# A change to a kernel

A Trainium2 kernel in raw Bass. Each change is traced through the code before it is run; then its result is given, and at the end why.

## The inputs

The reference program's inputs, by name, type and shape:

~~~text
L0_attn_x: float32 [8, 512, 128]
L0_attn_W_qkv: float32 [384, 128]
L0_attn_W_out: float32 [128, 128]
L0_ffn_W_r: float32 [128, 128]
L0_ffn_W_k: float32 [128, 128]
L0_ffn_W_v: float32 [128, 128]
L0_ffn_mu_r: float32 [128]
L0_ffn_mu_k: float32 [128]
~~~

## The kernel

This version passes the check below. Parts that the changes do not touch are left out, as marked.

~~~python
import concourse.bass as bass
from concourse import mybir
from contextlib import ExitStack
B, T, D = 8, 512, 128
H, HD = 16, 8
G = 4
NG = H // G
NB = T // 128
NN = B * NG
PARTS = 3
KR = PARTS * PARTS * HD
KM = KR + PARTS
VW = 32
# ... lines 14 to 27 stand in the diff
        def sb(name, shape, dt=f32):
            return ctx.enter_context(nc.sbuf_tensor(name, shape, dt))
        def sem(name):
            return ctx.enter_context(nc.semaphore(name))
        ident = sb("ident", [128, 128])
        ident_b = sb("ident_b", [128, 128], bf16)
        mask = sb("mask", [128, 128])
# ... lines 35 to 41 stand in the diff
        wo_t = sb("wo_t", [128, 128])
        ffn_t = sb("ffn_t", [128, 3, 128])
        mu = sb("mu", [128, 2])
        mu_rest = sb("mu_rest", [128, 2])
        z_all = sb("z_all", [128, B * NB, 128])
        v_all = sb("v_all", [128, B * NB, 128])
        stats = sb("stats", [128, B * NB, 6])
        mean = sb("mean", [128, B * NB])
        rstd = sb("rstd", [128, B * NB])
# ... lines 51 to 61 stand in the diff
        ka = sb("ka", [KM, NG, G * T], bf16)
        vs = sb("vs", [128, NG, NB, G, VW])
        probs = sb("probs", [128, 2, 10, 512])
        nmax = sb("nmax", [128, 2, G * NB])
        nmax_rest = sb("nmax_rest", [128, G * NB])
        nsplit = sb("nsplit", [128, 2, 128], bf16)
        nmax_t = sb("nmax_t", [PARTS * G * NB, 2, 128], bf16)
        o_raw = sb("o_raw", [128, T])
        den_inv = sb("den_inv", [128, NB, G])
        o_tok = sb("o_tok", [128, NB, H, HD])
        o_t = sb("o_t", [128, T])
        x1 = sb("x1", [128, 2, NB, 128])
# ... lines 74 to 103 stand in the diff
        mid_done = [sem(f"mid_done_{u}") for u in "qk"]
        lo_done = [sem(f"lo_done_{u}") for u in "qk"]
        parked = [[sem(f"parked_{u}{s}") for s in range(2)] for u in "qk"]
        qk_ld = [sem(f"qk_ld{c}") for c in range(NG)]
        max_ld = [sem(f"max_ld{c}") for c in range(NG)]
# ... lines 109 to 122 stand in the diff
                    step(b, c)
            with eng.Fori(1, B - 1) as b:
                for c in range(NG):
                    step(b, c)
            for c in range(NG):
                step(B - 1, c)
        def ahead(b, c, lead):
            bb, cc = b + (c + lead) // NG, (c + lead) % NG
            n = NG * bb + cc
            if isinstance(n, int) and not 0 <= n < NN:
                return None
            return n, bb, cc
# ... lines 135 to 166 stand in the diff
                    n, bb, cc = g
                    if not isinstance(b, int) or b >= 0:
                        sp.wait_ge(S["p2_ready"], 10 * (n - 3))
                    def rows(parts, lo, hi):
                        return parts[bb, cc, lo:hi].rearrange("a (d g) t -> (a d) (g t)", g=G)
                    for r in range(PARTS):
                        at = 24 * r
                        sp.dma_start(ka[at:at + 24, cc, :], rows(k_parts, 0, 3)).then_inc(qk_ld[cc], 16)
                        n1 = 3 - r
                        sp.dma_start(qa[at:at + 8 * n1, cc, :], rows(q_parts, r, 3)).then_inc(qk_ld[cc], 16)
                        if r:
                            sp.dma_start(qa[at + 8 * n1:at + 24, cc, :], rows(q_parts, 0, r)).then_inc(qk_ld[cc], 16)
                g = ahead(b, c, 2)
                if g:
                    n, bb, cc = g
                    sp.wait_ge(S["mt_ready"], n + 1)
                    for p in range(PARTS):
                        sp.dma_start(qa[KR + p:KR + p + 1, cc, :].rearrange("o (x q) -> o x q", q=128),
                                     nmax_t[16 * p:16 * p + 16, cc % 2, :]).then_inc(max_ld[cc], 16)
# ... lines 186 to 226 stand in the diff
                    pe.wait_ge(qk_ld[cc], 16 * 8 * (bb + 1))
                if not (isinstance(n, int) and n == 0 and t < 2):
                    pe.wait_ge(S["p1_reduced"], 6 * n + t - 1)
                i, g0, heads, per = P1[t]
                keys = 128 * (i + 1)
                for h in range(heads):
                    at = 512 * (h // per) + keys * (h % per)
# ... lines 234 to 267 left out
            def av(g, j):
                n, bb, cc = g
# ... lines 270 to 272 left out
                    pe.wait_ge(S["o_ready"], n)
                for h in range(G):
                    mm = pe.matmul(ps_o[32 * h:32 * h + 32, 128 * j:T], vs[:, cc, j, h, :],
# ... lines 276 to 287 stand in the diff
                pe.transpose(ps_m[:, 0:64].bitcast(bf16), nsplit[:, cc % 2, :], ident_b[:, :]).then_inc(S["mt_ps"], 1)
            def o_transposes(g):
                n, bb, cc = g
                pe.wait_ge(S["o_ready"], n + 1)
                for j in range(NB):
                    mm = pe.transpose(ps_m[:, 128 * j:128 * j + 128], o_raw[:, 128 * j:128 * j + 128], ident[:, :])
                mm.then_inc(S["ot_raw_ps"], 1)
            def step(b, c):
                new, scored, mult, maxed, post = (ahead(b, c, k) for k in (4, 2, 1, 3, 0))
# ... lines 297 to 302 left out
                def pv(j):
                    if mult:
# ... lines 305 to 320 stand in the diff
                p1(2)
                p2(4)
# ... lines 323 to 330 stand in the diff
                    mm.then_inc(S["otok_ps"], 1)
                p1(4)
# ... lines 333 to 337 left out
                if post and c == NG - 1:
                    pe.wait_ge(S["ot_ready"], post[1] + 1)
                    for j in range(NB):
                        mm = pe.matmul(ps_m[:, 128 * j:128 * j + 128], o_t[:, 128 * j:128 * j + 128],
                                       wo_t[:, :], start=True, stop=True)
                    mm.then_inc(S["y_ps"], 1)
# ... lines 344 to 417 stand in the diff
                    if not scored:
                        return
                    n, bb, cc = scored
                    for t in range(t0, t1):
                        if t == 0 and not (isinstance(n, int) and n < 2):
                            act.wait_ge(S["av_done"], n - 1)
                        act.wait_ge(S["p2_ready"], 10 * n + t + 1)
                        act.activation(probs[:, cc % 2, t, :], bank[t % 2][:, :], ACT.Exp,
                                       scale=SCALE).then_inc(S["exp_done"], 1)
                exps(0, 7)
                if post and c == NG - 1:
                    act.wait_ge(S["otok_ps"], post[1] + 1)
                    act.wait_ge(S["y_ps"], post[1])
                    copy(o_t[:, :], ps_m[:, :]).then_inc(S["ot_ready"], 1)
                exps(7, 9)
                if mult:
# ... lines 434 to 436 left out
                    copy(o_raw[:, :], ps_o[:, :]).then_inc(S["o_ready"], 1)
                exps(9, 10)
            groups(act, step)
            def root(k):
# ... lines 441 to 488 stand in the diff
                    if not new:
                        return
                    n, bb, cc = new
                    if t == 0 and not (isinstance(n, int) and n < 2):
                        dve.wait_ge(S["ns_ready"], n - 1)
                    dve.wait_ge(S["p1_ready"], 6 * n + t + 1)
                    i, g0, heads, per = P1[t]
                    keys = 128 * (i + 1)
                    src = wide[t % 2][:, 0:512 * (heads // per)].rearrange("p (k n) -> p k n", n=512)[:, :, 0:keys * per]
                    dst = nmax[:, cc % 2, :].rearrange("p (g i) -> p g i", i=NB)[:, g0:g0 + heads, i]
                    if per > 1:
# ... lines 500 to 512 stand in the diff
                    o = ps_m[:, :].rearrange("p (j g w) -> p j g w", j=NB, g=G)
                    dve.wait_ge(S["ot_raw_ps"], n + 1)
                    dve.wait_ge(S["o_normed"], n)
                    dve.wait_ge(S["otok_ps"], bb)
                    dve.reciprocal(den_inv[:, :, :], o[:, :, :, HD]).then_inc(S["den_ready"], 1)
# ... lines 518 to 525 stand in the diff
                        dve.wait_ge(S["z_in"], 16)
                    dve.wait_ge(S["y_ps"], bb + 1)
                    z = z_all[:, bass.ds(bb * NB, NB), :]
                    dve.tensor_tensor(z, ps_m[:, :].rearrange("p (i d) -> p i d", i=NB), z, ALU.add).then_inc(S["z_ready"], 1)
                    dve.wait_ge(S["z_ready"], bb + 1)
                    for j in range(NB):
                        dve.bn_stats(stats[:, bass.ds(bb * NB + j, 1), :].rearrange("p a k -> p (a k)"),
                                     z_all[:, bass.ds(bb * NB + j, 1), :].rearrange("p a d -> p (a d)")).then_inc(S["z_stats"], 1)
            groups(dve, step)
            chain = [0]
            def link(ins):
                chain[0] += 1
                ins.then_inc(S["norm_chain"], 1)
                dve.wait_ge(S["norm_chain"], chain[0])
            def norms(k):
# ... lines 541 to 547 left out
                dve.tensor_tensor(var[:, :], var[:, :], half[:, :], ALU.add).then_inc(S["var_ready"], 1)
                dve.wait_ge(S["std_ready"], k)
                dve.reciprocal(rstd[:, :], std[:, :]).then_inc(S["norm_ready"], 1)
                dve.wait_ge(S["norm_ready"], k)
            dve.wait_ge(S["z_stats"], B * NB)
            norms(1)
            def normalise(n, j, dst):
# ... lines 555 to 594 stand in the diff
        def _(pool):
# ... lines 596 to 613 stand in the diff
                    n, bb, cc = new
                    if not (isinstance(n, int) and n < 4):
                        wait(S["av_done"], n - 3)
                    src = v_all[:, bass.ds(bb * NB, NB), 32 * cc:32 * cc + 32].rearrange("p j (g d) -> p j g d", g=G)
                    pool.tensor_copy(vs[:, cc, :, :, 0:HD], src).then_inc(S["v_slot"], 1)
                if maxed:
                    n, bb, cc = maxed
                    nm, rest_, parts = nmax[:, cc % 2, :], nmax_rest[:, :], nsplit[:, cc % 2, :]
                    wait(S["p1_reduced"], 6 * n + 6)
# ... lines 623 to 631 left out
                if scored:
                    n, bb, cc = scored
# ... lines 634 to 637 left out
                    wait(S["exp_done"], 10 * n + 8)
                    keep_causal(probs[:, cc % 2, 0:8, 0:128])
                    keep_causal(probs[:, cc % 2, 4:8, 384:512])
# ... lines 641 to 658 stand in the diff
    angles = np.outer(np.arange(T, dtype=np.float32), freqs.astype(np.float32)).astype(np.float32)
    d_of_row = np.arange(128) // G % HD
    cos = np.cos(angles).T[d_of_row // 2]
    sin = np.sin(angles).T[d_of_row // 2] * np.where(d_of_row % 2, 1.0, -1.0)[:, None]
    eye = np.eye(128)
    causal = np.triu(np.full((128, 128), NEG), 1)
    return {n: np.ascontiguousarray(a, dtype=np.float32)
            for n, a in (("rope_cos", cos), ("rope_sin", sin), ("eye", eye), ("causal", causal))}
def kernel(L0_attn_x, L0_attn_W_qkv, L0_attn_W_out, L0_ffn_W_r, L0_ffn_W_k, L0_ffn_W_v, L0_ffn_mu_r, L0_ffn_mu_k):
    import numpy as _np
    import concourse.bacc as _bacc
    from concourse import mybir as _mybir
# ... lines 671 to 678 stand in the diff
        args.append(nc.dram_tensor(f"in_{name}", a.shape, _mybir.dt.from_np(a.dtype), kind="ExternalInput").ap())
    for name in ("q_parts", "k_parts"):
        args.append(nc.dram_tensor(name, (B, NG, PARTS, 32, T), _mybir.dt.bfloat16, kind="Internal").ap())
    args.append(nc.dram_tensor("out_0", (B, T, D), _mybir.dt.float32, kind="ExternalOutput").ap())
# ... lines 683 to 685 left out
~~~

## The check

Each version is built for the chip and then run in the instruction-level simulator with its race detector on. The run must end, and the outputs must be finite and agree with the reference within bounds. A version can fail by a data race, a semaphore race, a deadlock, NaN or inf, wrong values, a read of memory that it has not written, or a refusal by the build. The simulator fills memory that was never written with NaN and refuses most reads of bytes that still belong to an earlier tile.

## Change 1, to the kernel above

~~~diff
--- before.py
+++ after.py
@@ -14,14 +14,14 @@
 EPS = 1e-5
 NEG = -3.0e38
 SCALE = float(HD) ** -0.5
-def attention_block(nc, x, w_qkv, w_out, w_r, w_k, w_v, mu_r, mu_k, rope_cos, rope_sin, eye, causal,
+TWO_ONES = 1.0019378662109375
+def attention_block(nc, x, x_t, w_q, w_k, w_v, w_out, w_ffn, mu_r, mu_k, rope_cos, rope_sin, eye, causal,
                     q_parts, k_parts, out):
     f32 = mybir.dt.float32
     bf16 = mybir.dt.bfloat16
     ALU = mybir.AluOpType
     ACT = mybir.ActivationFunctionType
     AX = mybir.AxisListType
-    x_rows = x.rearrange("b (i p) d -> b p i d", p=128)
     out_rows = out.rearrange("b (i p) d -> b p i d", p=128)
     ctx = ExitStack()
     with ctx:
@@ -35,7 +35,6 @@
         mask_b = sb("mask_b", [128, 128], bf16)
         cos = sb("cos", [128, T])
         sin = sb("sin", [128, T])
-        w_rows = sb("w_rows", [128, 7, 128])
         wq_t = sb("wq_t", [128, 2, 128])
         wk_t = sb("wk_t", [128, 2, 128])
         wv_t = sb("wv_t", [128, 128])
@@ -51,11 +50,11 @@
         half = sb("half", [128, B * NB])
         var = sb("var", [128, B * NB])
         std = sb("std", [128, B * NB])
-        x_in = sb("x_in", [128, 2, NB, 128])
+        shift = sb("shift", [128, B * NB])
         xt = sb("xt", [128, 2, T])
         rot_a = sb("rot_a", [128, 2, T])
         rot_b = sb("rot_b", [128, 2, T])
-        rot = sb("rot", [128, 2, T])
+        rot = sb("rot", [128, 2, 2, T])
         rest = sb("rest", [128, 2, T])
         split = sb("split", [128, 2, 2, PARTS, T], bf16)
         qa = sb("qa", [KM, NG, G * T], bf16)
@@ -74,30 +73,28 @@
         x1_t = sb("x1_t", [128, 2, T + 1])
         scaled = sb("scaled", [128, 2, T])
         mixed = sb("mixed", [128, 2, 2, T])
-        k_relu = sb("k_relu", [128, T])
+        k_relu = sb("k_relu", [128, 2, T])
         k_sq = sb("k_sq", [128, 2, T])
-        gate_e = sb("gate_e", [128, T])
-        gate_d = sb("gate_d", [128, T])
-        gate = sb("gate", [128, T])
+        gate = sb("gate", [128, 2, T])
         gated = sb("gated", [128, T])
         bank = [ctx.enter_context(nc.psum_tensor(f"bank{i}", [128, 512], f32)) for i in range(2)]
         wide = [ctx.enter_context(nc.psum_tensor(f"wide{i}", [128, 1024], f32)) for i in range(2)]
         ps_o = ctx.enter_context(nc.psum_tensor("ps_o", [128, 512], f32))
         ps_m = ctx.enter_context(nc.psum_tensor("ps_m", [128, 512], f32))
-        ps_x = ps_m
         ps_qk = [wide[0][:, 0:512], wide[0][:, 512:1024], wide[1][:, 0:512], wide[1][:, 512:1024]]
-        ps_v = ps_o
+        ps_v = [ps_o, ps_m]
+        ps_x1t, ps_fv = bank, [ps_o, ps_m]
+        ps_k, ps_r = [wide[s][:, 0:512] for s in range(2)], [wide[s][:, 512:1024] for s in range(2)]
         S = {n: sem(n) for n in (
-            "weights_in consts_in z_in mu_in fills ident_cast w_ps w_ready mu_ready "
-            "xt_ps xt_ready proj_done q_mul qs_mul k_mul ks_mul q_ps qs_ps k_ps ks_ps "
-            "v_ps v_ready "
+            "weights_in late_weights_in consts_in rope_in z_in mu_in fills ka_ones ident_cast mu_ready "
+            "q_mul qs_mul k_mul ks_mul q_ps qs_ps k_ps ks_ps v_ps v_ready "
             "p1_ready p1_reduced ns_chain ns_ready mt_ps mt_ready "
             "p2_ready exp_done v_slot mask_done av_done o_ready ot_raw_ps den_ready o_normed "
             "otok_ps ot_ready y_ps z_ready z_stats "
-            "norm_chain var_ready std_ready norm_ready x1_ready x1_ps x1t_ready scaled_r scaled_k "
-            "mix_r mix_k kps rps relu_done sq_done exp_gate gate_one gate_inv vps2 gated_done z2_ready "
-            "z2_stats out_ready stored").split()}
-        x_in_ld = [sem(f"x_in_ld{s}") for s in range(2)]
+            "norm_chain var_ready std_ready norm_ready x1_ready x1_kept x1_ps x1t_ready scaled "
+            "mix_r mix_k fk_ps r_ps relu_done sq_done gate_ready fv_ps gated_done z2_ready "
+            "z2_stats shift_ready out_ready out_ready_act stored").split()}
+        xt_ld = [sem(f"xt_ld{s}") for s in range(2)]
         rot_done = [sem(f"rot_done_{u}") for u in "qk"]
         hi_done = [sem(f"hi_done_{u}") for u in "qk"]
         rest_done = [sem(f"rest_done_{u}") for u in "qk"]
@@ -109,14 +106,22 @@
         block = ctx.enter_context(nc.Block())
         mul_of = [S["q_mul"], S["qs_mul"], S["k_mul"], S["ks_mul"]]
         ps_of = [S["q_ps"], S["qs_ps"], S["k_ps"], S["ks_ps"]]
-        def pairs(eng, turn):
-            for s in range(2):
-                turn(s, 0, s, True)
+        def turns(eng, turn, lead):
+            for m in range(-lead, 2):
+                turn(m, m // 2, m % 2)
             with eng.Fori(1, B // 2 - 1) as i:
                 for s in range(2):
-                    turn(2 * i + s, i, s, True)
-            for s in range(2):
-                turn(B - 2 + s, B // 2 - 1, s, s == 0)
+                    turn(2 * i + s, i, s)
+            for m in range(B - 2, B):
+                turn(m, m // 2, m % 2)
+        def batch(m, i, s, lead):
+            n = m + lead
+            if isinstance(n, int) and not 0 <= n < B:
+                return None
+            return n, i + (s + lead) // 2, (s + lead) % 2
+        def after(eng, semaphore, value):
+            if not (isinstance(value, int) and value <= 0):
+                eng.wait_ge(semaphore, value)
         def groups(eng, step):
             for b in (-1, 0):
                 for c in range(NG):
@@ -135,32 +140,38 @@
         P1 = [(3, 0, 2, 1), (3, 2, 2, 1), (2, 0, 2, 1), (2, 2, 2, 1), (1, 0, 4, 2), (0, 0, 4, 4)]
         @block.sync
         def _(sp):
-            sp.dma_start(w_rows[:, 0:3, :], w_qkv.rearrange("(a p) c -> p a c", p=128)).then_inc(S["weights_in"], 16)
+            sp.dma_start(wq_t[:, :, :], w_q).then_inc(S["weights_in"], 16)
+            sp.dma_start(xt[:, 0, :], x_t[:, 0:T]).then_inc(xt_ld[0], 16)
+            sp.dma_start(wk_t[:, :, :], w_k).then_inc(S["weights_in"], 16)
+            sp.dma_start(wv_t[:, :], w_v).then_inc(S["weights_in"], 16)
+            sp.dma_start(cos[:, :], rope_cos).then_inc(S["rope_in"], 16)
+            sp.dma_start(sin[:, :], rope_sin).then_inc(S["rope_in"], 16)
+            sp.dma_start(xt[:, 1, :], x_t[:, T:2 * T]).then_inc(xt_ld[1], 16)
             sp.dma_start(ident[:, :], eye).then_inc(S["consts_in"], 16)
-            for s in range(2):
-                sp.dma_start(x_in[:, s], x_rows[s]).then_inc(x_in_ld[s], 16)
-            for a, w in ((3, w_out), (4, w_r), (5, w_k), (6, w_v)):
-                sp.dma_start(w_rows[:, a, :], w).then_inc(S["weights_in"], 16)
             sp.dma_start(mask[:, :], causal).then_inc(S["consts_in"], 16)
-            sp.dma_start(cos[:, :], rope_cos).then_inc(S["consts_in"], 16)
-            sp.dma_start(sin[:, :], rope_sin).then_inc(S["consts_in"], 16)
+            sp.dma_start(wo_t[:, :], w_out).then_inc(S["late_weights_in"], 16)
+            sp.dma_start(ffn_t[:, :, :], w_ffn).then_inc(S["late_weights_in"], 16)
             sp.dma_start(mu[:, 0:1], mu_r.rearrange("(p a) -> p a", a=1)).then_inc(S["mu_in"], 16)
             sp.dma_start(mu[:, 1:2], mu_k.rearrange("(p a) -> p a", a=1)).then_inc(S["mu_in"], 16)
             sp.dma_start(z_all[:, :, :], x.rearrange("b (i p) d -> p (b i) d", p=128)).then_inc(S["z_in"], 16)
-            def park(n, i, s, more):
-                if more and not (isinstance(n, int) and n >= B - 2):
-                    sp.wait_ge(S["xt_ps"], n + 1)
-                    sp.dma_start(x_in[:, s], x_rows[n + 2]).then_inc(x_in_ld[s], 16)
-                for u, parts in enumerate((q_parts, k_parts)):
-                    sp.wait_ge(lo_done[u], n + 1)
-                    for c in range(NG):
-                        sp.dma_start(parts[n, c].rearrange("a p t -> p a t"),
-                                     split[32 * c:32 * c + 32, u, s]).then_inc(parked[u][s], 16)
-            pairs(sp, park)
+            def park(m, i, s):
+                new, done = batch(m, i, s, 2), batch(m, i, s, 0)
+                if done and new:
+                    n, ii, ss = new
+                    sp.wait_ge(S["v_ps"], n - 1)
+                    sp.dma_start(xt[:, ss, :], x_t[:, bass.ds(n * T, T)]).then_inc(xt_ld[ss], 16)
+                if done:
+                    n, ii, ss = done
+                    for u, parts in enumerate((q_parts, k_parts)):
+                        sp.wait_ge(lo_done[u], n + 1)
+                        for c in range(NG):
+                            sp.dma_start(parts[n, c].rearrange("a p t -> p a t"),
+                                         split[32 * c:32 * c + 32, u, ss]).then_inc(parked[u][ss], 16)
+            turns(sp, park, 1)
             for u in range(2):
                 for s in range(2):
                     sp.wait_ge(parked[u][s], 16 * NG * (B // 2))
-            sp.wait_ge(S["fills"], 4)
+            sp.wait_ge(S["ka_ones"], 1)
             def feed(b, c):
                 g = ahead(b, c, 4)
                 if g:
@@ -186,41 +197,32 @@
             groups(sp, feed)
             with sp.Fori(0, B) as b:
                 sp.wait_ge(S["out_ready"], b + 1)
+                sp.wait_ge(S["out_ready_act"], b + 1)
                 sp.dma_start(out_rows[b], z_all[:, bass.ds(b * NB, NB), :]).then_inc(S["stored"], 16)
             sp.wait_ge(S["stored"], 16 * B)
         @block.tensor
         def _(pe):
-            pe.wait_ge(S["weights_in"], 16 * 5)
-            pe.wait_ge(S["consts_in"], 16 * 4)
-            for a in range(7):
-                mm = pe.transpose((bank[0] if a < 4 else bank[1])[:, 128 * (a % 4):128 * (a % 4) + 128],
-                                  w_rows[:, a, :], ident[:, :])
-            mm.then_inc(S["w_ps"], 1)
-            def x_transposes(n, i, s):
-                pe.wait_ge(x_in_ld[s], 16 * (i + 1))
-                pe.wait_ge(S["xt_ready"], n)
+            pe.wait_ge(S["weights_in"], 16 * 3)
+            def project(m, i, s):
+                new = batch(m, i, s, 1)
+                if not new:
+                    return
+                n, ii, ss = new
+                pe.wait_ge(xt_ld[ss], 16 * (ii + 1))
+                for a, w in enumerate((wq_t[:, 0, :], wq_t[:, 1, :], wk_t[:, 0, :], wk_t[:, 1, :])):
+                    after(pe, mul_of[a], n)
+                    pe.matmul(ps_qk[a], w, xt[:, ss, :], start=True, stop=True).then_inc(ps_of[a], 1)
+                after(pe, S["v_ready"], n - 1)
                 for j in range(NB):
-                    mm = pe.transpose(ps_x[:, 128 * j:128 * j + 128], x_in[:, s, j, :], ident[:, :])
-                mm.then_inc(S["xt_ps"], 1)
-            def project(n, i, s, more):
-                pe.wait_ge(S["xt_ready"], n + 1)
-                for a, w in enumerate((wq_t[:, 0, :], wq_t[:, 1, :], wk_t[:, 0, :], wk_t[:, 1, :])):
-                    pe.wait_ge(mul_of[a], n)
-                    pe.matmul(ps_qk[a], w, xt[:, s, :], start=True, stop=True).then_inc(ps_of[a], 1)
-                    if a == 1 and more:
-                        x_transposes(n + 1, i + s, 1 - s)
-                pe.wait_ge(S["v_ready"], n)
-                for j in range(NB):
-                    mm = pe.matmul(ps_v[:, 128 * j:128 * j + 128], xt[:, s, 128 * j:128 * j + 128],
+                    mm = pe.matmul(ps_v[ss][:, 128 * j:128 * j + 128], xt[:, ss, 128 * j:128 * j + 128],
                                    wv_t[:, :], start=True, stop=True)
                 mm.then_inc(S["v_ps"], 1)
-            x_transposes(0, 0, 0)
-            pe.wait_ge(S["w_ready"], 9)
-            pairs(pe, project)
+            turns(pe, project, 1)
             for m in mul_of:
                 pe.wait_ge(m, B)
             pe.wait_ge(S["v_ready"], B)
             pe.wait_ge(S["ident_cast"], 2)
+            pe.wait_ge(S["late_weights_in"], 32)
             def p1_tile(g, t):
                 n, bb, cc = g
                 if t == 0:
@@ -276,12 +278,6 @@
                                    p_block(cc % 2, h, j), start=(j == 0), stop=(j == NB - 1))
                 if j == NB - 1:
                     mm.then_inc(S["av_done"], 1)
-            def small_bank_free(b, c):
-                g = ahead(b, c, 0)
-                if g:
-                    pe.wait_ge(S["o_normed"], g[0])
-                    if c == 0:
-                        pe.wait_ge(S["z_ready"], g[1])
             def max_transpose(g):
                 n, bb, cc = g
                 pe.wait_ge(S["ns_ready"], n + 1)
@@ -305,16 +301,16 @@
                         av(mult, j)
                 p2(0)
                 p1(0)
-                small_bank_free(b, c)
-                if maxed:
-                    max_transpose(maxed)
                 p2(1)
                 pv(0)
                 p1(1)
                 p2(2)
-                if maxed:
-                    pe.wait_ge(S["mt_ready"], maxed[0] + 1)
                 if post:
+                    after(pe, S["o_normed"], post[0])
+                    last = post[0] + 3
+                    pe.wait_ge(S["mt_ready"], min(last, NN) if isinstance(last, int) else last)
+                    if c == 0:
+                        after(pe, S["z_ready"], post[1])
                     o_transposes(post)
                 p2(3)
                 pv(1)
@@ -323,8 +319,15 @@
                 p1(3)
                 p2(5)
                 pv(2)
+                if post:
+                    pe.wait_ge(S["o_normed"], post[0] + 1)
+                if maxed:
+                    if not post:
+                        after(pe, S["mt_ready"], maxed[0])
+                    max_transpose(maxed)
                 if post and c == NG - 1:
-                    pe.wait_ge(S["o_normed"], post[0] + 1)
+                    if maxed:
+                        pe.wait_ge(S["mt_ready"], maxed[0] + 1)
                     for j in range(NB):
                         mm = pe.transpose(ps_m[:, 128 * j:128 * j + 128],
                                           o_tok[:, j].rearrange("p h d -> p (h d)"), ident[:, :])
@@ -344,74 +347,56 @@
                 p2(9)
             groups(pe, step)
             pe.wait_ge(S["z_ready"], B)
-            def channel_mix(n, i, s, more):
-                xk = wide[s][:, 0:512]
-                rv = wide[s][:, 512:1024]
-                pe.wait_ge(S["x1_ready"], n + 1)
-                pe.wait_ge(S["relu_done"], n)
-                for j in range(NB):
-                    mm = pe.transpose(xk[:, 128 * j:128 * j + 128], x1[:, s, j, :], ident[:, :])
-                mm.then_inc(S["x1_ps"], 1)
-                pe.wait_ge(S["mix_r"], n + 1)
-                pe.wait_ge(S["gated_done"], n)
-                for j in range(NB):
-                    mm = pe.matmul(rv[:, 128 * j:128 * j + 128], mixed[:, s, 0, 128 * j:128 * j + 128],
-                                   ffn_t[:, 0, :], start=True, stop=True)
-                mm.then_inc(S["rps"], 1)
-                pe.wait_ge(S["mix_k"], n + 1)
-                pe.matmul(xk, ffn_t[:, 1, :], mixed[:, s, 1, :], start=True, stop=True).then_inc(S["kps"], 1)
-                pe.wait_ge(S["sq_done"], n + 1)
-                pe.wait_ge(S["exp_gate"], n + 1)
-                for j in range(NB):
-                    mm = pe.matmul(rv[:, 128 * j:128 * j + 128], k_sq[:, s, 128 * j:128 * j + 128],
-                                   ffn_t[:, 2, :], start=True, stop=True)
-                mm.then_inc(S["vps2"], 1)
-            pairs(pe, channel_mix)
+            def channel_mix(m, i, s):
+                new, mid, old = (batch(m, i, s, k) for k in (2, 1, 0))
+                if new:
+                    n, _, ss = new
+                    pe.wait_ge(S["x1_ready"], n + 1)
+                    after(pe, S["x1t_ready"], n - 1)
+                    for j in range(NB):
+                        mm = pe.transpose(ps_x1t[ss][:, 128 * j:128 * j + 128], x1[:, ss, j, :], ident[:, :])
+                    mm.then_inc(S["x1_ps"], 1)
+                if mid:
+                    n, _, ss = mid
+                    pe.wait_ge(S["mix_r"], n + 1)
+                    after(pe, S["gate_ready"], n - 1)
+                    for j in range(NB):
+                        mm = pe.matmul(ps_r[ss][:, 128 * j:128 * j + 128], mixed[:, ss, 0, 128 * j:128 * j + 128],
+                                       ffn_t[:, 0, :], start=True, stop=True)
+                    mm.then_inc(S["r_ps"], 1)
+                    pe.wait_ge(S["mix_k"], n + 1)
+                    after(pe, S["relu_done"], n - 1)
+                    pe.matmul(ps_k[ss], ffn_t[:, 1, :], mixed[:, ss, 1, :], start=True, stop=True).then_inc(S["fk_ps"], 1)
+                if old:
+                    n, _, ss = old
+                    pe.wait_ge(S["sq_done"], n + 1)
+                    after(pe, S["gated_done"], n - 1)
+                    for j in range(NB):
+                        mm = pe.matmul(ps_fv[ss][:, 128 * j:128 * j + 128], k_sq[:, ss, 128 * j:128 * j + 128],
+                                       ffn_t[:, 2, :], start=True, stop=True)
+                    mm.then_inc(S["fv_ps"], 1)
+            turns(pe, channel_mix, 2)
         @block.scalar
         def _(act):
             def copy(dst, src):
                 return act.activation(dst, src, ACT.Copy)
-            act.wait_ge(S["w_ps"], 1)
-            for a, w in ((0, wq_t), (1, wk_t)):
-                src = bank[0][:, 128 * a:128 * a + 128].rearrange("p (c g d) -> p c g d", g=G, d=HD)
-                for c in range(NG):
-                    plain = w[:, 0, 32 * c:32 * c + 32].rearrange("p (d g) -> p g d", g=G)
-                    first = copy(plain, src[:, c])
-                    if c == NG - 1:
-                        first.then_inc(S["w_ready"], 1)
-                    swap = w[:, 1, 32 * c:32 * c + 32].rearrange("p (e f g) -> p g e f", f=2, g=G)
-                    pair = src[:, c].rearrange("p g (e f) -> p g e f", f=2)
-                    for f in range(2):
-                        last = copy(swap[:, :, :, f], pair[:, :, :, 1 - f])
-                        if c == NG - 1:
-                            last.then_inc(S["w_ready"], 1)
-            copy(wv_t[:, :], bank[0][:, 256:384]).then_inc(S["w_ready"], 1)
-            copy(wo_t[:, :], bank[0][:, 384:512]).then_inc(S["w_ready"], 1)
-            copy(ffn_t[:, :, :], bank[1][:, 0:384].rearrange("p (a n) -> p a n", a=3)).then_inc(S["w_ready"], 1)
-            def evacuate_xt(n, i, s):
-                act.wait_ge(S["xt_ps"], n + 1)
-                if not (isinstance(n, int) and n < 2):
-                    act.wait_ge(S["v_ps"], n - 1)
-                copy(xt[:, s, :], ps_x[:, :]).then_inc(S["xt_ready"], 1)
-            def split_parts(n, i, s, more):
+            def split_parts(m, i, s):
+                new, old = batch(m, i, s, 1), batch(m, i, s, 0)
                 for u in range(2):
-                    act.wait_ge(rot_done[u], n + 1)
-                    act.wait_ge(parked[u][s], 16 * NG * i)
-                    copy(split[:, u, s, 0], rot[:, u, :]).then_inc(hi_done[u], 1)
-                    if u == 0 and more:
-                        evacuate_xt_next(n, i, s)
-                for u in range(2):
-                    act.wait_ge(rest_done[u], n + 1)
-                    copy(split[:, u, s, 1], rest[:, u, :]).then_inc(mid_done[u], 1)
-                act.wait_ge(S["v_ps"], n + 1)
-                copy(v_all[:, bass.ds(n * NB, NB), :].rearrange("p i d -> p (i d)"), ps_v[:, :]).then_inc(S["v_ready"], 1)
-            def evacuate_xt_next(n, i, s):
-                act.wait_ge(S["xt_ps"], n + 2)
-                if not (isinstance(n, int) and n < 1):
-                    act.wait_ge(S["v_ps"], n)
-                copy(xt[:, 1 - s, :], ps_x[:, :]).then_inc(S["xt_ready"], 1)
-            evacuate_xt(0, 0, 0)
-            pairs(act, split_parts)
+                    if new:
+                        n, ii, ss = new
+                        act.wait_ge(rot_done[u], n + 1)
+                        after(act, parked[u][ss], 16 * NG * ii)
+                        copy(split[:, u, ss, 0], rot[:, ss, u, :]).then_inc(hi_done[u], 1)
+                    if old:
+                        n, ii, ss = old
+                        act.wait_ge(rest_done[u], n + 1)
+                        copy(split[:, u, ss, 1], rest[:, u, :]).then_inc(mid_done[u], 1)
+                if new:
+                    n, ii, ss = new
+                    act.wait_ge(S["v_ps"], n + 1)
+                    copy(v_all[:, bass.ds(n * NB, NB), :].rearrange("p i d -> p (i d)"), ps_v[ss][:, :]).then_inc(S["v_ready"], 1)
+            turns(act, split_parts, 1)
             def step(b, c):
                 scored, mult, post = (ahead(b, c, k) for k in (2, 1, 0))
                 def exps(t0, t1):
@@ -441,48 +426,65 @@
                 act.wait_ge(S["var_ready"], k)
                 act.activation(std[:, :], var[:, :], ACT.Sqrt).then_inc(S["std_ready"], 1)
             root(1)
-            def mix(n, i, s, more):
-                xk = wide[s][:, 0:512]
-                rv = wide[s][:, 512:1024]
-                act.wait_ge(S["x1_ps"], n + 1)
-                if not (isinstance(n, int) and n < 2):
-                    act.wait_ge(S["mix_k"], n - 1)
-                copy(x1_t[:, s, 1:T + 1], xk).then_inc(S["x1t_ready"], 1)
-                act.wait_ge(S["x1t_ready"], n + 1)
-                act.wait_ge(S["mu_ready"], 1)
-                act.wait_ge(S["mix_r"], n)
-                act.activation(scaled[:, 0, :], x1_t[:, s, 1:T + 1], ACT.Copy, scale=mu[:, 0:1]).then_inc(S["scaled_r"], 1)
-                act.wait_ge(S["rps"], n + 1)
-                act.wait_ge(S["gate_one"], n)
-                act.activation(gate_e[:, :], rv, ACT.Exp, scale=-1.0).then_inc(S["exp_gate"], 1)
-                act.wait_ge(S["kps"], n + 1)
-                act.wait_ge(S["sq_done"], n)
-                act.activation(k_relu[:, :], xk, ACT.Relu).then_inc(S["relu_done"], 1)
-            pairs(act, mix)
+            act.wait_ge(S["mu_in"], 32)
+            def mix(m, i, s):
+                new, mid = (batch(m, i, s, k) for k in (2, 1))
+                if new:
+                    n, _, ss = new
+                    act.wait_ge(S["x1_ps"], n + 1)
+                    after(act, S["mix_k"], n - 1)
+                    copy(x1_t[:, ss, 1:T + 1], ps_x1t[ss][:, :]).then_inc(S["x1t_ready"], 1)
+                if mid:
+                    n, _, ss = mid
+                    act.wait_ge(S["r_ps"], n + 1)
+                    after(act, S["gated_done"], n - 1)
+                    act.activation(gate[:, ss, :], ps_r[ss], ACT.Sigmoid).then_inc(S["gate_ready"], 1)
+                    act.wait_ge(S["fk_ps"], n + 1)
+                    after(act, S["sq_done"], n - 1)
+                    act.activation(k_relu[:, ss, :], ps_k[ss], ACT.Relu).then_inc(S["relu_done"], 1)
+                if new:
+                    act.wait_ge(S["x1t_ready"], new[0] + 1)
+                    for a, name in enumerate(("mix_r", "mix_k")):
+                        after(act, S[name], new[0])
+                        act.activation(scaled[:, a, :], x1_t[:, ss_of(new), 1:T + 1], ACT.Copy,
+                                       scale=mu[:, a:a + 1]).then_inc(S["scaled"], 1)
+            def ss_of(g):
+                return g[2]
+            turns(act, mix, 2)
             root(2)
+            act.wait_ge(S["shift_ready"], 1)
+            with act.Fori(0, B) as b:
+                at = b * NB + 3
+                z = z_all[:, bass.ds(at, 1), :].rearrange("p a d -> p (a d)")
+                act.activation(z, z, ACT.Identity, scale=rstd[:, bass.ds(at, 1)],
+                               bias=shift[:, bass.ds(at, 1)]).then_inc(S["out_ready_act"], 1)
         @block.vector
         def _(dve):
             dve.memset(vs[:, :, :, :, :], 1.0).then_inc(S["fills"], 1)
             dve.memset(x1_t[:, :, 0:1], 0.0).then_inc(S["fills"], 1)
             dve.memset(nsplit[:, :, :], 0.0).then_inc(S["fills"], 1)
-            dve.memset(ka[64:KM, :, :], 1.0).then_inc(S["fills"], 1)
-            dve.wait_ge(S["consts_in"], 16 * 4)
-            dve.wait_ge(S["mu_in"], 32)
+            dve.wait_ge(S["rope_in"], 32)
+            def rotate(m, i, s):
+                new, old = batch(m, i, s, 1), batch(m, i, s, 0)
+                for u in range(2):
+                    if new:
+                        n = new[0]
+                        for a in (2 * u, 2 * u + 1):
+                            dve.wait_ge(ps_of[a], n + 1)
+                            after(dve, rot_done[u], n)
+                            dst, table = ((rot_a, cos), (rot_b, sin))[a % 2]
+                            dve.tensor_tensor(dst[:, u, :], ps_qk[a], table[:, :], ALU.mult).then_inc(mul_of[a], 1)
+                    if old:
+                        n, _, ss = old
+                        dve.wait_ge(hi_done[u], n + 1)
+                        after(dve, lo_done[u], n)
+                        dve.tensor_tensor(rest[:, u, :], rot[:, ss, u, :], split[:, u, ss, 0], ALU.subtract).then_inc(rest_done[u], 1)
+            turns(dve, rotate, 1)
+            dve.wait_ge(S["consts_in"], 32)
             dve.tensor_copy(ident_b[:, :], ident[:, :]).then_inc(S["ident_cast"], 1)
             dve.tensor_copy(mask_b[:, :], mask[:, :]).then_inc(S["ident_cast"], 1)
+            dve.wait_ge(S["mu_in"], 32)
             dve.tensor_scalar(mu_rest[:, :], mu[:, :], -1.0, 1.0, ALU.mult, ALU.add).then_inc(S["mu_ready"], 1)
-            def rotate(n, i, s, more):
-                for a in range(4):
-                    u = a // 2
-                    dve.wait_ge(ps_of[a], n + 1)
-                    dve.wait_ge(rot_done[u], n)
-                    dst, table = ((rot_a, cos), (rot_b, sin))[a % 2]
-                    dve.tensor_tensor(dst[:, u, :], ps_qk[a], table[:, :], ALU.mult).then_inc(mul_of[a], 1)
-                for u in range(2):
-                    dve.wait_ge(hi_done[u], n + 1)
-                    dve.wait_ge(lo_done[u], n)
-                    dve.tensor_tensor(rest[:, u, :], rot[:, u, :], split[:, u, s, 0], ALU.subtract).then_inc(rest_done[u], 1)
-            pairs(dve, rotate)
             def step(b, c):
                 new, maxed, post = (ahead(b, c, k) for k in (4, 3, 0))
                 def reduce(t):
@@ -500,13 +502,6 @@
                         src = wide[t % 2][:, 0:keys * heads].rearrange("p (h m) -> p h m", m=keys)
                     dve.tensor_reduce(dst, src, AX.X, ALU.max, negate=True).then_inc(S["p1_reduced"], 1)
                 reduce(0)
-                if maxed:
-                    n, bb, cc = maxed
-                    dve.wait_ge(S["mt_ps"], n + 1)
-                    if not (isinstance(n, int) and n < 2):
-                        b2, c2 = bb + (cc - 2) // NG, (cc - 2) % NG
-                        dve.wait_ge(max_ld[c2], 16 * PARTS * (b2 + 1))
-                    dve.tensor_copy(nmax_t[:, cc % 2, :], ps_m[0:PARTS * G * NB, 0:64].bitcast(bf16)).then_inc(S["mt_ready"], 1)
                 reduce(1)
                 if post:
                     n, bb, cc = post
@@ -518,8 +513,17 @@
                     dve.wait_ge(S["den_ready"], n + 1)
                     dve.tensor_tensor(o_tok[:, :, G * cc:G * cc + G, :], o[:, :, :, 0:HD],
                                       den_inv[:, :, :].unsqueeze(3).to_broadcast((128, NB, G, HD)), ALU.mult).then_inc(S["o_normed"], 1)
-                for t in range(2, 6):
-                    reduce(t)
+                reduce(2)
+                reduce(3)
+                if maxed:
+                    n, bb, cc = maxed
+                    dve.wait_ge(S["mt_ps"], n + 1)
+                    if not (isinstance(n, int) and n < 2):
+                        b2, c2 = bb + (cc - 2) // NG, (cc - 2) % NG
+                        dve.wait_ge(max_ld[c2], 16 * PARTS * (b2 + 1))
+                    dve.tensor_copy(nmax_t[:, cc % 2, :], ps_m[0:PARTS * G * NB, 0:64].bitcast(bf16)).then_inc(S["mt_ready"], 1)
+                reduce(4)
+                reduce(5)
                 if post and c == NG - 1:
                     bb = post[1]
                     if isinstance(bb, int) and bb == 0 or not isinstance(bb, int):
@@ -555,40 +559,43 @@
                 at = n * NB + j
                 return dve.tensor_scalar(dst, z_all[:, bass.ds(at, 1), :].rearrange("p a d -> p (a d)"),
                                          mean[:, bass.ds(at, 1)], rstd[:, bass.ds(at, 1)], ALU.subtract, ALU.mult)
-            def mix(n, i, s, more):
-                rv = wide[s][:, 512:1024]
-                if not (isinstance(n, int) and n < 2):
-                    dve.wait_ge(S["z2_ready"], n - 1)
-                    dve.wait_ge(S["x1_ps"], n - 1)
-                for j in range(NB):
-                    last = normalise(n, j, x1[:, s, j, :])
-                last.then_inc(S["x1_ready"], 1)
-                if not (isinstance(n, int) and n < 2):
-                    dve.wait_ge(S["kps"], n - 1)
-                dve.wait_ge(S["scaled_r"], n + 1)
-                dve.scalar_tensor_tensor(out=mixed[:, s, 0, :], in0=x1_t[:, s, 0:T], scalar=mu_rest[:, 0:1],
-                                         in1=scaled[:, 0, :], op0=ALU.mult, op1=ALU.add).then_inc(S["mix_r"], 1)
-                dve.wait_ge(S["scaled_k"], n + 1)
-                dve.scalar_tensor_tensor(out=mixed[:, s, 1, :], in0=x1_t[:, s, 0:T], scalar=mu_rest[:, 1:2],
-                                         in1=scaled[:, 1, :], op0=ALU.mult, op1=ALU.add).then_inc(S["mix_k"], 1)
-                dve.wait_ge(S["exp_gate"], n + 1)
-                dve.wait_ge(S["gate_inv"], n)
-                dve.tensor_scalar(gate_d[:, :], gate_e[:, :], 1.0, None, ALU.add).then_inc(S["gate_one"], 1)
-                dve.wait_ge(S["gate_one"], n + 1)
-                dve.reciprocal(gate[:, :], gate_d[:, :]).then_inc(S["gate_inv"], 1)
-                dve.wait_ge(S["gate_inv"], n + 1)
-                dve.wait_ge(S["vps2"], n + 1)
-                dve.wait_ge(S["z2_ready"], n)
-                dve.tensor_tensor(gated[:, :], rv, gate[:, :], ALU.mult).then_inc(S["gated_done"], 1)
-                dve.wait_ge(S["z2_ready"], n + 1)
-                for j in range(NB):
-                    dve.bn_stats(stats[:, bass.ds(n * NB + j, 1), :].rearrange("p a k -> p (a k)"),
-                                 z_all[:, bass.ds(n * NB + j, 1), :].rearrange("p a d -> p (a d)")).then_inc(S["z2_stats"], 1)
-            pairs(dve, mix)
+            dve.wait_ge(S["mu_ready"], 1)
+            def mix(m, i, s):
+                new, old = batch(m, i, s, 2), batch(m, i, s, 0)
+                if new:
+                    n, _, ss = new
+                    after(dve, S["x1_kept"], n - 1)
+                    after(dve, S["x1_ps"], n - 1)
+                    for j in range(NB):
+                        last = normalise(n, j, x1[:, ss, j, :])
+                    last.then_inc(S["x1_ready"], 1)
+                if old:
+                    n, _, ss = old
+                    dve.wait_ge(S["fv_ps"], n + 1)
+                    dve.wait_ge(S["gate_ready"], n + 1)
+                    after(dve, S["z2_ready"], n)
+                    dve.tensor_tensor(gated[:, :], ps_fv[ss][:, :], gate[:, ss, :], ALU.mult).then_inc(S["gated_done"], 1)
+                if new:
+                    n, _, ss = new
+                    after(dve, S["fk_ps"], n - 1)
+                    for a, name in enumerate(("mix_r", "mix_k")):
+                        dve.wait_ge(S["scaled"], 2 * n + a + 1)
+                        dve.scalar_tensor_tensor(out=mixed[:, ss, a, :], in0=x1_t[:, ss, 0:T],
+                                                 scalar=mu_rest[:, a:a + 1], in1=scaled[:, a, :],
+                                                 op0=ALU.mult, op1=ALU.add).then_inc(S[name], 1)
+                if old:
+                    n, _, ss = old
+                    dve.wait_ge(S["z2_ready"], n + 1)
+                    for j in range(NB):
+                        dve.bn_stats(stats[:, bass.ds(n * NB + j, 1), :].rearrange("p a k -> p (a k)"),
+                                     z_all[:, bass.ds(n * NB + j, 1), :].rearrange("p a d -> p (a d)")).then_inc(S["z2_stats"], 1)
+            turns(dve, mix, 2)
             dve.wait_ge(S["z2_stats"], B * NB)
             norms(2)
+            link(dve.tensor_tensor(half[:, :], mean[:, :], rstd[:, :], ALU.mult))
+            dve.tensor_scalar(shift[:, :], half[:, :], -1.0, None, ALU.mult).then_inc(S["shift_ready"], 1)
             with dve.Fori(0, B) as b:
-                for j in range(NB):
+                for j in range(3):
                     last = normalise(b, j, z_all[:, bass.ds(b * NB + j, 1), :].rearrange("p a d -> p (a d)"))
                 last.then_inc(S["out_ready"], 1)
         @block.gpsimd
@@ -596,18 +603,24 @@
             def wait(semaphore, value):
                 pool.wait_ge(semaphore, value)
                 pool.nop(nofuse=True)
-            def rotate(n, i, s, more):
+            pool.memset(ka[64:KM, :, :].bitcast(f32), TWO_ONES).then_inc(S["ka_ones"], 1)
+            pool.wait_ge(S["ka_ones"], 1)
+            def rotate(m, i, s):
+                new, old = batch(m, i, s, 1), batch(m, i, s, 0)
                 for u in range(2):
-                    pool.wait_ge(mul_of[2 * u], n + 1)
-                    pool.wait_ge(mul_of[2 * u + 1], n + 1)
-                    pool.wait_ge(rest_done[u], n)
-                    pool.tensor_tensor(rot[:, u, :], rot_a[:, u, :], rot_b[:, u, :], ALU.add).then_inc(rot_done[u], 1)
-                for u in range(2):
-                    pool.wait_ge(mid_done[u], n + 1)
-                    pool.tensor_tensor(split[:, u, s, 2], rest[:, u, :], split[:, u, s, 1], ALU.subtract).then_inc(lo_done[u], 1)
-            pairs(pool, rotate)
+                    if new:
+                        n, _, ss = new
+                        pool.wait_ge(mul_of[2 * u], n + 1)
+                        pool.wait_ge(mul_of[2 * u + 1], n + 1)
+                        after(pool, rest_done[u], n - 1)
+                        pool.tensor_tensor(rot[:, ss, u, :], rot_a[:, u, :], rot_b[:, u, :], ALU.add).then_inc(rot_done[u], 1)
+                    if old:
+                        n, _, ss = old
+                        pool.wait_ge(mid_done[u], n + 1)
+                        pool.tensor_tensor(split[:, u, ss, 2], rest[:, u, :], split[:, u, ss, 1], ALU.subtract).then_inc(lo_done[u], 1)
+            turns(pool, rotate, 1)
             pool.wait_ge(S["v_ready"], B)
-            pool.wait_ge(S["fills"], 4)
+            pool.wait_ge(S["fills"], 3)
             def step(b, c):
                 new, maxed, scored = (ahead(b, c, k) for k in (4, 3, 2))
                 if new:
@@ -641,18 +654,25 @@
                     wait(S["exp_done"], 10 * n + 10)
                     keep_causal(probs[:, cc % 2, 8:10, :].rearrange("p t (k q) -> p (t k) q", k=2)[:, :, 0:128])
             groups(pool, step)
-            def mix(n, i, s, more):
-                pool.wait_ge(S["x1t_ready"], n + 1)
-                wait(S["mix_k"], n)
-                pool.tensor_scalar(scaled[:, 1, :], x1_t[:, s, 1:T + 1], mu[:, 1:2], None, ALU.mult).then_inc(S["scaled_k"], 1)
-                pool.wait_ge(S["relu_done"], n + 1)
-                if not (isinstance(n, int) and n < 2):
-                    pool.wait_ge(S["vps2"], n - 1)
-                pool.tensor_tensor(k_sq[:, s, :], k_relu[:, :], k_relu[:, :], ALU.mult).then_inc(S["sq_done"], 1)
-                pool.wait_ge(S["gated_done"], n + 1)
-                pool.tensor_tensor(z_all[:, bass.ds(n * NB, NB), :].rearrange("p i d -> p (i d)"), gated[:, :],
-                                   x1[:, s].rearrange("p i d -> p (i d)"), ALU.add).then_inc(S["z2_ready"], 1)
-            pairs(pool, mix)
+            def mix(m, i, s):
+                new, mid, old = (batch(m, i, s, k) for k in (2, 1, 0))
+                if new:
+                    n, _, ss = new
+                    wait(S["x1_ready"], n + 1)
+                    pool.tensor_copy(z_all[:, bass.ds(n * NB, NB), :].rearrange("p i d -> p (i d)"),
+                                     x1[:, ss].rearrange("p i d -> p (i d)")).then_inc(S["x1_kept"], 1)
+                if mid:
+                    n, _, ss = mid
+                    pool.wait_ge(S["relu_done"], n + 1)
+                    after(pool, S["fv_ps"], n - 1)
+                    pool.tensor_tensor(k_sq[:, ss, :], k_relu[:, ss, :], k_relu[:, ss, :], ALU.mult).then_inc(S["sq_done"], 1)
+                if old:
+                    n, _, ss = old
+                    pool.wait_ge(S["x1_kept"], n + 1)
+                    pool.wait_ge(S["gated_done"], n + 1)
+                    z = z_all[:, bass.ds(n * NB, NB), :].rearrange("p i d -> p (i d)")
+                    pool.tensor_tensor(z, gated[:, :], z, ALU.add).then_inc(S["z2_ready"], 1)
+            turns(pool, mix, 2)
 def shape_constants():
     import numpy as np
     freqs = np.float32(1.0) / np.float32(10000.0) ** (np.arange(0, HD, 2, dtype=np.float32) / np.float32(HD))
@@ -671,8 +691,16 @@
     from concourse.bass_utils import run_bass_kernel_spmd as _run
     nc = _bacc.Bacc("TRN2", target_bir_lowering=False, num_devices=1)
     arrays, args = {}, []
-    given = [("x", L0_attn_x), ("w_qkv", L0_attn_W_qkv), ("w_out", L0_attn_W_out), ("w_r", L0_ffn_W_r),
-             ("w_k", L0_ffn_W_k), ("w_v", L0_ffn_W_v), ("mu_r", L0_ffn_mu_r), ("mu_k", L0_ffn_mu_k)]
+    wq, wk, wv = (_np.asarray(L0_attn_W_qkv)[D * a:D * a + D] for a in range(3))
+    order = _np.arange(D).reshape(NG, G, HD).transpose(0, 2, 1)
+    swapped = order.reshape(NG, HD // 2, 2, G)[:, :, ::-1]
+    rows = _np.stack([order.reshape(-1), swapped.reshape(-1)])
+    given = [("x", L0_attn_x), ("x_t", _np.asarray(L0_attn_x).reshape(B * T, D).T),
+             ("w_q", wq[rows].transpose(2, 0, 1)), ("w_k", wk[rows].transpose(2, 0, 1)), ("w_v", wv.T),
+             ("w_out", _np.asarray(L0_attn_W_out).T),
+             ("w_ffn", _np.stack([_np.asarray(L0_ffn_W_r).T, _np.asarray(L0_ffn_W_k).T,
+                                  _np.asarray(L0_ffn_W_v).T], axis=1)),
+             ("mu_r", L0_ffn_mu_r), ("mu_k", L0_ffn_mu_k)]
     for name, a in given + list(shape_constants().items()):
         a = _np.ascontiguousarray(a)
         arrays[f"in_{name}"] = a
~~~

### Trace

**Step 1, the hunks.**
- Signature and constants: TWO_ONES; host-transposed `x_t`, `w_q`, `w_k`, `w_v`, `w_out`, `w_ffn`.
- Buffers: `w_rows`, `x_in`, `gate_e`, `gate_d` go; `shift` arrives; `rot`, `k_relu`, `gate` get two slots; `ps_v` is ps_o/ps_m; `ps_x1t` is bank, `ps_fv` is ps_o/ps_m, `ps_k`/`ps_r` are wide halves; new semaphores.
- `pairs` becomes `turns`, `batch`, `after`.
- sync: direct loads, `xt_ld`, `park`, `ka_ones`, `out_ready_act`.
- tensor: `project`, ps_m order in the group step, `channel_mix` in three stages.
- scalar: `split_parts`, `mix`, and block j=3 of each output.
- vector: `rotate`, later `nmax_t` copy, `mix`, `shift`.
- gpsimd: ka memset, `rotate`, `mix`.
- host: weight permutation and argument list.

**Step 2, host layout.** Old column 32c+4d+g of `wq_t[:,0]` held feature 32c+8g+d. `order` is reshape (4,4,8) transposed to (c,d,g), with value 32c+8g+d: equal. `swapped` splits d into (e,f) and reverses f, as `pair[:, :, :, 1 - f]` did. `wq[rows].transpose(2,0,1)` is (128,2,128), the shape of `wq_t`. `w_ffn`, stacked on axis 1, gives (in,3,out) in order r,k,v, matching indices 0,1,2 of `ffn_t`. The argument order follows the signature.

**Step 3, space and banks.** Per partition, 3584+4096+4096 bytes go and 4096+2048+2048+128 arrive, so use shrinks. PSUM stays at 2+4+2 banks.

**Step 4, turns.** With B=8 the integer trips are m=-lead..1, the loop gives m=2..5, then 6,7. With lead 2, m=-2 gives i=-1, s=0, hence n=0, ii=0, ss=0; m=-1 gives new 1/slot 1 and mid 0/slot 0. In the loop the largest n is 5+2=7. At m=6, n=8 returns None. Every batch appears once.

**Step 5, xt slots.** Can the load of n overwrite xt still being read? `sp.wait_ge(S["v_ps"], n - 1)` needs batch n-2's v matmuls, the last readers of that slot; the Trainium skill's TensorE page says matmuls complete in program order. n=2 waits 1, n=7 waits 6. One load per slot is in flight, since v_ps for n-2 follows PE's wait on `xt_ld`. `weights_in` is read only at its full 48, `rope_in` at 32.

**Step 6, projection.** `rot[ss]` for n=2 needs `rest_done` ≥ 1: DVE has read batch 0, having itself waited for `hi_done` ≥ 1, so ACT's read is done too. `rest[u]` for n is held by `lo_done` ≥ n, and pool reached that only after `mid_done`. `rot_a` is held by `rot_done` ≥ n. `ps_v[ss]` for n=2 needs `v_ready` ≥ 1, batch 0 read. `split` slot reuse waits `parked` ≥ 64·ii.

Cycle? Turn m=1: SP loads batch 3 before waiting `lo_done` ≥ 2; pool's rot for n=2 needs PE's n=2, whose xt was loaded at m=0; ACT's hi for n=2 needs `parked` 64, issued at m=0. Every wait points to earlier work.

**Step 7, ka ones.** 0x3F803F80 is 1+16256/2^23 = 1.0019378662109375, two bf16 ones. 8192 bf16 elements make 4096 words. Rows 64..71 are later overwritten by DMA: is that ordered? `sp.wait_ge(S["ka_ones"], 1)` precedes `groups(sp, feed)`, and PE reads after `qk_ld`. GpSimd writes SBUF here, which is legal. `fills` now totals 3 and pool waits 3.

**Step 8, constants.** PE no longer waits `consts_in`; does it see `ident`? `ident_cast` ≥ 2 comes from DVE after `consts_in` ≥ 32, and stands before the first transpose. `late_weights_in` 32 covers `wo_t` and `ffn_t`. ACT waits `mu_in` 32 itself.

**Step 9, ps_m in the group step.** The order is now o_transposes(n), max_transpose(n+3), otok and y at c=3.
- o_transposes: the last max transpose was group n+2, so the required `mt_ready` is n+3. n=0 waits 3; n=30 waits min(33,32)=32. At c=0 `z_ready` ≥ bb covers y.
- max_transpose: `o_normed` ≥ n+1 has DVE finished with ps_m. At b=-1 `after(pe, S["mt_ready"], maxed[0])` covers the previous group.
- otok: `mt_ready` ≥ maxed+1 if maxed; at n=31 the capped wait of 32 covers the last one.

All ps_m pairs are ordered, so no bank conflict appears.

**Step 10, cycles there.** DVE takes the max copy after reduce(3). PE has issued p1(0..3) before max_transpose. p1(4) needs 6n+3 reductions and p1(5) needs 6n+4, both before or at reduce(3). PE's `ns_ready` comes from pool's maxed part, placed before pool waits on `exp_done`. SP's group `mt_ready` ≥ n+1 at lead 2 was supplied one step earlier. DVE's `max_ld` for n-2 was also sent a step earlier. Could pool overwrite `nsplit` before its later transpose? Lines 623 to 631 are left out, yet the printed `wait(S["p1_reduced"], 6 * n + 6)` follows DVE's earlier `mt_ps` wait for group n-1, so the read of n-2 is over.

**Step 11, channel mix slots.** x1: `x1_kept` and `x1_ps` ≥ n-1. x1_t: `mix_k` ≥ n-1. mixed: `fk_ps` ≥ n-1, issued after the r matmuls. scaled: each half waits its own mix count ≥ n, and DVE waits 2n+a+1. k_relu: `sq_done`; k_sq: `fv_ps`; gate: `gated_done`, all ≥ n-1. The PSUM slots wait x1t_ready, gate_ready, relu_done, gated_done ≥ n-1. gated is single and waits `z2_ready` ≥ n.

**Step 12, z_all.** Pool overwrites z_all[n] with x1 after `x1_ready`, carried by the last normalise, so DVE's reads are over. The in-place add waits `x1_kept` ≥ n+1 on pool itself and `gated_done`. Statistics wait `z2_ready` ≥ n+1.

**Step 13, cycle in the mix.** Turn m: DVE normalises m+2; PE transposes it, then does mid m+1 using `mix_r` of the previous turn; ACT relus m+1 and scales m+2; PE's old needs `sq_done` m+1, from the prior turn. DVE gates m, mixes m+2, then waits `z2_ready` m+1, for which pool needs only relu m+1 and gated m. No wait closes a ring. At m=7 only old remains.

**Step 14, output.** z·rstd + shift with shift = -mean·rstd equals the subtract-multiply. `half` is rewritten after norms(2) and `link` waits before it is read. ACT reads after `shift_ready`; DVE writes j=0..2 and ACT j=3, disjoint. SP waits both counters at b+1. `ACT.Sigmoid` equals 1/(1+exp(-r)). Each DVE operation has at most one PSUM input.

**Step 15, weighing.** No fault stands. The riskiest new access is the transposed maximum written into ps_m after the attention transposes, closed by `pe.wait_ge(S["o_normed"], post[0] + 1)`. The remaining doubt is in builder handling of the bitcast memset and in numeric detail. The forecast is a pass.

Verdict before the run: it passes the check (chance of passing: 88 in 100).

### Result

The version passed the check.

## Why change 1 passed

A near version deadlocked:

~~~text
DeadlockException: Deadlock detected!
simulate(): machine quiescent with 7 timeline(s) still parked — deadlock:
  Core 0: PE waits for DVE, DVE waits for PL, PL waits for ACT, ACT waits for PE.
  The program has branches, so an instruction said to be still to come may never run.
  Core 0: PE is stuck at I-1925 (EventSemaphore, just before kernel.py:357): x1_ready (Sem144) is 2 and must be >= 3. DVE I-3271 (TensorScalarPtr, kernel.py:560) would add 1, but comes 4 instructions after I-3267, where DVE is stuck; 3 more instructions would add to it.
[cut]
~~~

From that version to this one:

~~~diff
--- before.py
+++ after.py
@@ -92,5 +92,5 @@
             "p2_ready exp_done v_slot mask_done av_done o_ready ot_raw_ps den_ready o_normed "
             "otok_ps ot_ready y_ps z_ready z_stats "
-            "norm_chain var_ready std_ready norm_ready x1_ready x1_ps x1t_ready scaled "
+            "norm_chain var_ready std_ready norm_ready x1_ready x1_kept x1_ps x1t_ready scaled "
             "mix_r mix_k fk_ps r_ps relu_done sq_done gate_ready fv_ps gated_done z2_ready "
             "z2_stats shift_ready out_ready out_ready_act stored").split()}
@@ -565,5 +565,5 @@
                 if new:
                     n, _, ss = new
-                    after(dve, S["z2_ready"], n - 1)
+                    after(dve, S["x1_kept"], n - 1)
                     after(dve, S["x1_ps"], n - 1)
                     for j in range(NB):
@@ -656,5 +656,10 @@
             groups(pool, step)
             def mix(m, i, s):
-                mid, old = batch(m, i, s, 1), batch(m, i, s, 0)
+                new, mid, old = (batch(m, i, s, k) for k in (2, 1, 0))
+                if new:
+                    n, _, ss = new
+                    wait(S["x1_ready"], n + 1)
+                    pool.tensor_copy(z_all[:, bass.ds(n * NB, NB), :].rearrange("p i d -> p (i d)"),
+                                     x1[:, ss].rearrange("p i d -> p (i d)")).then_inc(S["x1_kept"], 1)
                 if mid:
                     n, _, ss = mid
@@ -664,7 +669,8 @@
                 if old:
                     n, _, ss = old
+                    pool.wait_ge(S["x1_kept"], n + 1)
                     pool.wait_ge(S["gated_done"], n + 1)
-                    pool.tensor_tensor(z_all[:, bass.ds(n * NB, NB), :].rearrange("p i d -> p (i d)"), gated[:, :],
-                                       x1[:, ss].rearrange("p i d -> p (i d)"), ALU.add).then_inc(S["z2_ready"], 1)
+                    z = z_all[:, bass.ds(n * NB, NB), :].rearrange("p i d -> p (i d)")
+                    pool.tensor_tensor(z, gated[:, :], z, ALU.add).then_inc(S["z2_ready"], 1)
             turns(pool, mix, 2)
 def shape_constants():
~~~

The sharpest risk is reuse of the two `x1` slots in the three-stage mix. In turn m, DVE first normalises batch m+2 into the slot of batch m. The passing code guards this with `after(dve, S["x1_kept"], n - 1)`. Pool raises that count by copying x1 into `z_all` when the batch is new, two turns earlier, and the later add reads `z_all` instead of `x1`. For n=2 the needed copy belongs to turn m=-2.

The near version waited with `after(dve, S["z2_ready"], n - 1)`. For n=2, DVE needed `z2_ready` ≥ 1. Pool produces that only after `gated_done` ≥ 1, which DVE issues later in the same turn 0, so DVE waited on its own later work.

The message fits. PE is stuck with `x1_ready` at 2, needing 3, for batch 2. DVE waits for Pool, and Pool waits for ACT, likely at `relu_done` ≥ 2 for batch 1. ACT waits for PE, likely at `x1_ps` ≥ 3. Those last two waits are read from the code, since the message names only the engines.

The rule comes from the code: a wait must not need an increment that depends on a later instruction of the waiting engine's own queue. The pass shows that the simulated schedule ends; no chip run is shown.

The trace in hindsight. Steps 11 and 12 decided it: they name `x1_kept` ≥ n-1 as the slot guard and place the x1 copy in `z_all` before the in-place add. Step 13 is partly false: "pool needs only relu m+1 and gated m". In turn m Pool also waits `x1_ready` ≥ m+3, `fv_ps` ≥ m and `x1_kept` ≥ m+1. The first matters, because DVE must have normalised batch m+2 before Pool can finish batch m. The near version's Pool had no such wait; its ring closed through PE's wait on `x1_ready`. Step 13 never tested the `x1_kept` wait at DVE's head. Step 15 ranked `ps_m` as riskiest and missed this place. Step 10 rested partly on left-out lines but used printed waits. The result settles the doubt over the bitcast memset and the numeric detail for this check.

To carry over. When a software pipeline normalises a later batch before finishing an older one, check that the slot-reuse wait at the head of the turn does not need an increment that depends on the same engine's work later in that turn.
